# A change to a kernel

A Trainium2 kernel in Tile for eight cores. Each change is traced through the code before it is run; then its result is given, and at the end why.

## The inputs

From the reference program:

~~~python
kernel_name = 'mk_prb_d1_jaxref_r8_713634'
_drawn_inputs = setup_float32
def setup_float32(seed: int=0):
    np.random.seed(seed)
    _w = jnp.asarray
    def _L0_attn_setup():
        import math
        import jax, jax.numpy as jnp
        import numpy as np
        D_MODEL = 128
        N_HEADS = 16
        HEAD_DIM = D_MODEL // N_HEADS
        def build_rope_cache(seq_len, head_dim):
            half = head_dim // 2
            inv_freq = 1.0 / 10000.0 ** (jnp.arange(half, dtype=jnp.float32) / half)
            pos = jnp.arange(seq_len, dtype=jnp.float32)
            angles = jnp.outer(pos, inv_freq)
            return (jnp.cos(angles)[None, None], jnp.sin(angles)[None, None])
        def apply_rope(x, cos, sin):
            half = x.shape[-1] // 2
            x1, x2 = (x[..., :half], x[..., half:])
            return jnp.concatenate((x1 * cos - x2 * sin, x1 * sin + x2 * cos), axis=-1)
        key = jax.random.key(0)
        ks = jax.random.split(key, 5)
        B, S = (2, 256)
        bound = 1.0 / math.sqrt(D_MODEL)
        x = jax.random.normal(ks[0], (B, S, D_MODEL), dtype=jnp.float32)
        qkv_w = jax.random.uniform(ks[1], (3 * D_MODEL, D_MODEL), minval=-bound, maxval=bound, dtype=jnp.float32)
        qkv_b = jax.random.uniform(ks[2], (3 * D_MODEL,), minval=-bound, maxval=bound, dtype=jnp.float32)
        out_w = jax.random.uniform(ks[3], (D_MODEL, D_MODEL), minval=-bound, maxval=bound, dtype=jnp.float32)
        out_b = jax.random.uniform(ks[4], (D_MODEL,), minval=-bound, maxval=bound, dtype=jnp.float32)
        return {'x': x, 'qkv_w': qkv_w, 'qkv_b': qkv_b, 'out_w': out_w, 'out_b': out_b}
    _L0_attn_in = _L0_attn_setup()
    def _L0_ffn_setup():
        import jax, jax.numpy as jnp
        import numpy as np
        TOP_K = 2
        key = jax.random.key(0)
        ks = jax.random.split(key, 6)
        B, S, D, F, E = (2, 256, 128, 512, 8)
        sd = 1.0 / np.sqrt(D)
        sf = 1.0 / np.sqrt(F)
        return {'x': jax.random.normal(ks[0], (B, S, D), jnp.float32), 'gate_w': jax.random.normal(ks[1], (D, E), jnp.float32) * sd, 'w1': jax.random.normal(ks[2], (E, D, F), jnp.float32) * sd, 'b1': jax.random.normal(ks[3], (E, F), jnp.float32) * 0.01, 'w2': jax.random.normal(ks[4], (E, F, D), jnp.float32) * sf, 'b2': jax.random.normal(ks[5], (E, D), jnp.float32) * 0.01}
    _L0_ffn_in = _L0_ffn_setup()
    _d = {'L0_attn_x': _L0_attn_in['x'], 'L0_attn_qkv_w': _L0_attn_in['qkv_w'], 'L0_attn_qkv_b': _L0_attn_in['qkv_b'], 'L0_attn_out_w': _L0_attn_in['out_w'], 'L0_attn_out_b': _L0_attn_in['out_b'], 'L0_ffn_gate_w': _L0_ffn_in['gate_w'], 'L0_ffn_w1': _L0_ffn_in['w1'], 'L0_ffn_b1': _L0_ffn_in['b1'], 'L0_ffn_w2': _L0_ffn_in['w2'], 'L0_ffn_b2': _L0_ffn_in['b2']}
    _x0 = _d['L0_attn_x']
    _d['L0_attn_x'] = jax.random.normal(jax.random.fold_in(jax.random.key(0), 1), (8, 512, 128), dtype=_x0.dtype)
    del _x0
    return _d
def setup_float32(seed=0):
    import zlib
    import numpy as np
    out = dict(_drawn_inputs(seed))
    spreads = {}
    factors = {'L0_ffn_b1': 8.0, 'L0_ffn_b2': 8.0}
    for name, (base, spread) in spreads.items():
        noise = np.random.default_rng([zlib.crc32(name.encode()), seed]).standard_normal(out[name].shape)
        drawn = base * np.exp(spread * noise) if base else spread * noise
        out[name] = jnp.asarray(drawn.astype(out[name].dtype))
    for name, factor in factors.items():
        out[name] = (out[name] * factor).astype(out[name].dtype)
    return out
def setup_inputs():
    return {k: jnp.asarray(v).astype(jnp.bfloat16) for k, v in setup_float32(0).items()}
~~~

## The kernel

This version passes the check below.

~~~python
import numpy as np
import ml_dtypes
from contextlib import ExitStack
from concourse import bass, mybir
from concourse.libnrt import PhysicalAddress, logical_to_physical_core_id
from concourse.replica_groups import get_dma_mask_from_physical
BF = mybir.dt.bfloat16
F32 = mybir.dt.float32
U32 = mybir.dt.uint32
ACT = mybir.ActivationFunctionType
ALU = mybir.AluOpType
ENG = mybir.EngineType
S, D, H, HD = 512, 128, 16, 8
E, F = 8, 512
NT = S // 128
CAP = 56
SAFE = 64.0
BIG = 3.0e38
A_ID, A_CS, A_END = 0, 256, 768
B_TRI, B_HM, B_I8, B_IS, B_CS, B_END = 0, 128, 640, 648, 1160, 1672
def input_shard_spec():
    return {"L0_attn_x": (("core_a", "core_b", "hbm"), None, None)}
def _tables():
    half = HD // 2
    inv = (1.0 / 10000.0 ** (np.arange(half, dtype=np.float32) / half)).astype(np.float32)
    ang = np.outer(np.arange(S, dtype=np.float32), inv)
    cs = np.zeros((128, 2, S), np.float32)
    for p in range(128):
        cs[p, 0] = np.cos(ang[:, p % 4])
        cs[p, 1] = np.sin(ang[:, p % 4]) * (-1.0 if p % 8 < 4 else 1.0)
    a = np.zeros((128, A_END), np.float32)
    a[:, 0:128] = np.eye(128)
    for p in range(128):
        a[p ^ 4, 128 + p] = 1.0
    a[:, A_CS:] = cs[:, :, 0:256].reshape(128, 512)
    b = np.zeros((128, B_END), np.float32)
    k = np.arange(128)[:, None]
    q = np.arange(128)[None, :]
    b[:, B_TRI : B_TRI + 128] = k <= q
    for p in range(128):
        j = (p % 32) // 8
        b[p, B_HM + j * 128 : B_HM + (j + 1) * 128] = 1.0
    b[:, B_I8 : B_I8 + 8] = np.arange(8)
    s = np.arange(1, 65)
    b[:, B_IS : B_IS + 512] = np.repeat(np.where(s <= CAP, s, -1), 8)
    b[:, B_CS:] = cs[:, :, 256:512].reshape(128, 512)
    return a.astype(ml_dtypes.bfloat16), b.astype(ml_dtypes.bfloat16)
def _head_blocks():
    p = np.arange(128)
    return (p[:, None] // HD == p[None, :] // HD).astype(ml_dtypes.bfloat16)
def _phys(logical, node):
    return PhysicalAddress.from_phys(logical_to_physical_core_id(logical, node), node_id=node)
def _to_rank0(arm):
    dst = _phys(arm.logical - arm.logical % 8, arm.node_id_4)
    return dict(
        pid=dst.pnc,
        routing_id=dst.rid,
        dma_engine_mask=get_dma_mask_from_physical(arm.pa.phys, dst.phys),
    )
def kernel(tc, ins, outs):
    nc = tc.nc
    x_d = ins["L0_attn_x"]
    qkvw_d, qkvb_d = ins["L0_attn_qkv_w"], ins["L0_attn_qkv_b"]
    ow_d, ob_d = ins["L0_attn_out_w"], ins["L0_attn_out_b"]
    gw_d = ins["L0_ffn_gate_w"]
    w1_d, b1_d, w2_d, b2_d = ins["L0_ffn_w1"], ins["L0_ffn_b1"], ins["L0_ffn_w2"], ins["L0_ffn_b2"]
    out = outs[0]
    a_np, b_np = _tables()
    a_d = nc.inline_tensor(a_np, name="ctab_a")
    b_d = nc.inline_tensor(b_np, name="ctab_b")
    blk_d = nc.inline_tensor(_head_blocks(), name="cblk")
    z_d = nc.inline_tensor(np.zeros((1, E * F), ml_dtypes.bfloat16), name="czero")
    with ExitStack() as es:
        P = es.enter_context(tc.sbuf_pool(name="per", bufs=1))
        W = es.enter_context(tc.sbuf_pool(name="work", bufs=3))
        PS = es.enter_context(tc.psum_pool(name="ps", bufs=3))
        PM = es.enter_context(tc.psum_pool(name="pm", bufs=2))
        def psS(shape=(128, 2, 512), dt=F32):
            return PS.tile(list(shape), dt, name="psS", tag="psS")
        def psM(shape, dt=F32):
            return PM.tile(shape, dt, name="psM", tag="psM")
        mm = nc.tensor.matmul
        V = nc.vector
        PO = nc.gpsimd
        x_sb = P.tile([128, NT, D], BF, name="x_sb")
        xr = x_d[0, :, :].rearrange("(c p) d -> p c d", p=128)
        ta = P.tile([128, A_END], BF, name="ta")
        tb = P.tile([128, B_END], BF, name="tb")
        wq_sb = P.tile([128, 2, D], BF, name="wq_sb")
        wvo_sb = P.tile([128, 2, D], BF, name="wvo_sb")
        gw_sb = P.tile([128, E], BF, name="gw_sb")
        w1_sb = P.tile([128, E, F], BF, name="w1_sb")
        w2_sb = P.tile([128, E, 4, D], BF, name="w2_sb")
        bq = P.tile([128, D], BF, name="bq")
        wl = P.tile([128, E, F], BF, name="wl")
        w1m = P.tile([128, E, F], BF, name="w1m")
        bo = P.tile([128, D], BF, name="bo")
        warm = P.tile([128, 512], BF, name="warm")
        blk = P.tile([128, 128], BF, name="blk")
        es.enter_context(tc.manual_schedule(engines={ENG.PE, ENG.Activation, ENG.DVE, ENG.SP, ENG.Pool}))
        nc.scalar.preload_act_table_set("natural_log_exp_and_others")
        V.memset(bq[:], 0.0)
        V.memset(warm[:], 0.0)
        nc.sync.dma_start(out=x_sb[:, 0:2, :], in_=xr[:, 0:2, :])
        nc.scalar.dma_start(out=ta[:], in_=a_d[:])
        nc.sync.dma_start(out=wq_sb[:], in_=qkvw_d[0:256, :].rearrange("(t p) d -> p t d", p=128))
        PO.dma_start(out=x_sb[:, 2:4, :], in_=xr[:, 2:4, :])
        nc.sync.dma_start(out=bq[0:6:2, :], in_=qkvb_d[:].rearrange("(t d) -> t d", t=3))
        bsrc = qkvb_d[:].rearrange("(t h f i) -> t h f i", t=3, f=2, i=4)
        bdst = bq[1:5:2, :].rearrange("p (h f i) -> p h f i", f=2, i=4)
        nc.scalar.dma_start(out=bdst[:, :, 0, :], in_=bsrc[0:2, :, 1, :])
        nc.scalar.dma_start(out=bdst[:, :, 1, :], in_=bsrc[0:2, :, 0, :])
        PO.dma_start(out=gw_sb[:], in_=gw_d[:, :])
        nc.sync.dma_start(out=tb[:], in_=b_d[:])
        nc.sync.dma_start(out=wvo_sb[:, 0, :], in_=qkvw_d[256:384, :])
        nc.sync.dma_start(out=wvo_sb[:, 1, :], in_=ow_d[:, :])
        eps = P.tile([128, 1], F32, name="eps")
        V.memset(eps[:], 1e-5)
        V.memset(bo[:], 0.0)
        ones_mat = P.tile([128, 128], BF, name="ones_mat")
        V.memset(ones_mat[:], 1.0)
        vp = P.tile([128, NT, H, 9], BF, name="vp")
        PO.memset(vp[:], 1.0)
        PO.dma_start(out=blk[:], in_=blk_d[:])
        PO.dma_start(out=bo[0:8, :], in_=b2_d[:, :])
        PO.dma_start(out=bo[8:9, :], in_=ob_d[:].unsqueeze(0))
        gatep = P.tile([128, NT, 128], BF, name="gatep")
        PO.memset(gatep[:], 0.0)
        PO.memset(gatep[:, :, 8:9], 1.0)
        nc.sync.dma_start(out=w1_sb[0:127, :, :], in_=w1_d[:, 0:127, :].rearrange("e d f -> d e f"))
        nc.sync.dma_start(out=w1_sb[127:128, :, :], in_=b1_d[:, :].unsqueeze(0))
        nc.sync.dma_start(out=wl[127:128, :, :].rearrange("p e f -> p (e f)"), in_=z_d[:])
        nc.sync.dma_start(out=wl[0:127, :, :], in_=w1_d[:, 127, :].unsqueeze(0).broadcast_to([127, E, F]))
        nc.sync.dma_start(out=w2_sb[:], in_=w2_d[:, :, :].rearrange("e (c f) d -> f e c d", f=128))
        ident = ta[:, 0:128]
        idperm = ta[:, 0:256]
        csA = ta[:, A_CS:A_END].rearrange("p (s n) -> p s n", s=2)
        csB = tb[:, B_CS:B_END].rearrange("p (s n) -> p s n", s=2)
        tri = tb[:, B_TRI : B_TRI + 128]
        hmask = tb[:, B_HM : B_HM + 512].rearrange("p (j n) -> p j n", j=4)
        iota8 = tb[:, B_I8 : B_I8 + 8]
        iotas = tb[:, B_IS : B_IS + 512].rearrange("p (s e) -> p s e", e=8)
        pwarm = psM([128, 512])
        for _ in range(6):
            mm(pwarm[:], lhsT=warm[:, 0:128], rhs=warm[:], start=True, stop=True)
        st6 = P.tile([128, NT, 6], F32, name="st6")
        mv = P.tile([128, NT, 2], F32, name="mv")
        lnv = P.tile([128, NT], F32, name="lnv")
        rstd = P.tile([128, NT], F32, name="rstd")
        xn = P.tile([128, NT, D], BF, name="xn")
        xnT = P.tile([128, S], BF, name="xnT")
        xT = P.tile([128, S], BF, name="xT")
        wqk = P.tile([128, 2, 2, 128], BF, name="wqk")
        wvo = P.tile([128, 2, 128], BF, name="wvo")
        wvT, woT = wvo[:, 0, :], wvo[:, 1, :]
        def stats(c0):
            for c in (c0, c0 + 1):
                V.bn_stats(st6[:, c, :], x_sb[:, c, :])
            for c in (c0, c0 + 1):
                V.bn_aggr(mv[:, c, :], st6[:, c, :])
        def rst(c0):
            nc.scalar.activation(lnv[:, c0 : c0 + 2], mv[:, c0 : c0 + 2, 1], ACT.Ln, bias=eps[:])
            nc.scalar.activation(rstd[:, c0 : c0 + 2], lnv[:, c0 : c0 + 2], ACT.Exp, scale=-0.5)
        def norm(c0):
            for c in (c0, c0 + 1):
                V.tensor_scalar(
                    xn[:, c, :], x_sb[:, c, :], mv[:, c, 0:1], rstd[:, c : c + 1], op0=ALU.subtract, op1=ALU.mult
                )
        def trans(c0, src, dst, copy):
            px = psM([128, 2, 128], BF)
            for c in range(2):
                nc.tensor.transpose(px[:, c, :], src[:, c0 + c, :], ident)
            copy(dst[:, c0 * 128 : c0 * 128 + 256], px[:].rearrange("p c t -> p (c t)"))
        rot = P.tile([128, 2, S], BF, name="rot")
        qm = P.tile([128, 4, S], BF, name="qm")
        kT = rot[:, 1, :]
        def qk_bias(ts, pq4=None):
            if pq4 is None:
                pq4 = psS()[:].rearrange("p t (s n) -> p t s n", s=2)
            for t in ts:
                mm(
                    pq4[:, t, :, :],
                    lhsT=bq[:],
                    rhs=ident[:, 2 * t : 2 * t + 2].unsqueeze(2).broadcast_to([128, 2, 256]),
                    start=True,
                    stop=False,
                    skip_group_check=True,
                )
            return pq4
        def qk(c0, pq4):
            n0 = c0 * 128
            for t in range(2):
                for s in range(2):
                    mm(
                        pq4[:, t, s, :],
                        lhsT=wqk[:, t, s, :],
                        rhs=xnT[:, n0 : n0 + 256],
                        start=False,
                        stop=(s == 1),
                        skip_group_check=True,
                    )
            return pq4
        def rope_mul(c0, pq4, lo, n):
            c = csA if c0 == 0 else csB
            tt = W.tile([128, 2, 2, n], BF, name="tt")
            V.tensor_tensor(
                tt[:],
                pq4[:, :, :, lo : lo + n],
                c[:, :, lo : lo + n].unsqueeze(1).broadcast_to([128, 2, 2, n]),
                op=ALU.mult,
            )
            return tt
        def rope_add(c0, tt, lo, n, mid=lambda: None):
            o = c0 * 128 + lo
            V.tensor_tensor(rot[:, :, o : o + n], tt[:, :, 0, :], tt[:, :, 1, :], op=ALU.add)
            mid()
            V.tensor_tensor(
                qm[:, :, o : o + n],
                rot[:, 0, o : o + n].unsqueeze(1).broadcast_to([128, 4, n]),
                hmask,
                op=ALU.mult,
            )
        def rope(c0, pq4, lo, n):
            rope_add(c0, rope_mul(c0, pq4, lo, n), lo, n)
        def vproj(c0):
            pv = psM([128, 2, 128])
            for c in range(2):
                n0 = (c0 + c) * 128
                mm(pv[:, c, :], lhsT=xnT[:, n0 : n0 + 128], rhs=wvT, start=True, stop=False)
                mm(pv[:, c, :], lhsT=ident[:, 4:5].broadcast_to([128, 128]), rhs=bq[:], start=False, stop=True)
            return pv
        def vcopy(c0, pv):
            V.tensor_copy(vp[:, c0 : c0 + 2, :, 0:8], pv[:].rearrange("p c (h d) -> p c h d", d=8))
        scale = 1.0 / float(np.sqrt(HD))
        aT = P.tile([128, NT, 128], BF, name="aT")
        po_of = {}
        pend = []
        def keep_warm(o, first):
            mm(o, lhsT=warm[:, 0:128], rhs=warm[:, 0 : o.shape[-1]], start=first, stop=first, skip_group_check=True)
        def score_mm(qb, kb, gp):
            ps = psS()
            for gi in range(2):
                g = gp * 2 + gi
                mm(
                    ps[:, gi, :].rearrange("p (j q) -> p j q", j=4),
                    lhsT=kT[32 * g : 32 * g + 32, kb * 128 : (kb + 1) * 128],
                    rhs=qm[32 * g : 32 * g + 32, :, qb * 128 : (qb + 1) * 128],
                    start=True,
                    stop=True,
                )
            return ps
        def expo(qb, kb, gp, ps):
            pT = W.tile([128, 8, 128], BF, name="pT", bufs=8)
            nc.scalar.activation(pT[:], ps[:].rearrange("p g (j q) -> p (g j) q", j=4), ACT.Exp, scale=scale)
            if kb == qb:
                PO.affine_select(
                    pT[:],
                    pT[:],
                    pattern=[[0, 8], [1, 128]],
                    base=0,
                    channel_multiplier=-1,
                    compare_op=ALU.is_ge,
                    fill=0.0,
                )
            pend.append((qb, kb, gp, pT))
        def score(qb, kb, gp):
            expo(qb, kb, gp, score_mm(qb, kb, gp))
        def score2(qb, kb):
            pss = [score_mm(qb, kb, gp) for gp in range(2)]
            for gp in range(2):
                expo(qb, kb, gp, pss[gp])
        def av(n=1, dummies=0):
            for _ in range(n):
                qb, kb, gp, pT = pend.pop(0)
                if qb not in po_of:
                    bank = psM([128, 512])
                    po_of[qb] = [bank[:, 0 : H * 9].rearrange("p (h d) -> p h d", d=9), 0, bank]
                po, done, bank = po_of[qb]
                total = (qb + 1) * 2
                for hh in range(8):
                    mm(
                        po[:, gp * 8 + hh, :],
                        lhsT=pT[:, hh, :],
                        rhs=vp[:, kb, gp * 8 + hh, :],
                        start=(done == 0 and hh == 0),
                        stop=(done == total - 1 and hh == 7),
                        skip_group_check=True,
                    )
                po_of[qb][1] += 1
                for _ in range(dummies):
                    keep_warm(bank[:, 144:512], False)
        def finish(qb):
            po = po_of[qb][0]
            rec = W.tile([128, H], F32, name="rec")
            V.reciprocal(rec[:], po[:, :, 8])
            at = W.tile([128, H, 8], BF, name="at")
            V.tensor_tensor(at[:], po[:, :, 0:8], rec[:].unsqueeze(2).broadcast_to([128, H, 8]), op=ALU.mult)
            return at
        def finish_t(qb, at):
            pat = psM([128, 128], BF)
            nc.tensor.transpose(pat[:], at[:].rearrange("p h d -> p (h d)"), ident)
            V.tensor_copy(aT[:, qb, :], pat[:])
        rs = P.tile([128, 2], BF, name="rs")
        chk = P.tile([1, 4], F32, name="chk")
        flag = P.tile([1, 2], mybir.dt.int32, name="flag")
        limit = (SAFE / ((D + 1) * scale)) ** 2
        def gram():
            pg = psM([128, 2, 128])
            for t in range(2):
                mm(pg[:, t, :], lhsT=wqk[:, t, 0, :], rhs=wqk[:, t, 0, :], start=True, stop=False)
                mm(pg[:, t, :], lhsT=bq[:], rhs=bq[:], start=False, stop=True)
            return pg
        def gram_bound(pg):
            gm = W.tile([128, 2, 128], F32, name="gm", bufs=1)
            V.tensor_tensor(gm[:], pg[:], blk[:].unsqueeze(1).broadcast_to([128, 2, 128]), op=ALU.mult)
            yield
            with nc.allow_low_precision(reason="a bound with a wide margin"):
                V.tensor_reduce(rs[:], gm[:], axis=mybir.AxisListType.X, op=ALU.add, apply_absolute_value=True)
        def check_mm(sel):
            pc = psM([1, 2 * 128 + NT * 8])
            for t in range(2):
                mm(pc[:, t * 128 : (t + 1) * 128], lhsT=rs[:, t : t + 1], rhs=ident, start=True, stop=True)
            mm(pc[:, 256:], lhsT=ones_mat[:, 0:1], rhs=sel[:].rearrange("p c e -> p (c e)"), start=True, stop=True)
            V.tensor_reduce(
                chk[:, 0:2], pc[:, 0:256].rearrange("p (t n) -> p t n", t=2), axis=mybir.AxisListType.X, op=ALU.max
            )
            V.tensor_reduce(chk[:, 2:3], pc[:, 256:], axis=mybir.AxisListType.X, op=ALU.max)
            V.tensor_tensor(chk[:, 3:4], chk[:, 0:1], chk[:, 1:2], op=ALU.mult)
            V.tensor_scalar(flag[:, 1:2], chk[:, 3:4], limit, None, op0=ALU.is_gt)
            V.scalar_tensor_tensor(
                flag[:, 0:1], chk[:, 2:3], CAP + 0.5, flag[:, 1:2], op0=ALU.is_gt, op1=ALU.max
            )
        stats(0)
        rst(0)
        pw = psS()
        trans(0, x_sb, xT, nc.scalar.copy)
        for t in range(2):
            mm(pw[:, 0, t * 256 : (t + 1) * 256], lhsT=wq_sb[:, t, :], rhs=idperm, start=True, stop=True)
        norm(0)
        nc.scalar.copy(wqk[:].rearrange("p t s d -> p (t s d)"), pw[:, 0, :])
        pqA = qk_bias((0,))
        trans(0, xn, xnT, V.tensor_copy)
        qk_bias((1,), pqA)
        stats(2)
        qk(0, pqA)
        rst(2)
        rope(0, pqA, 0, 128)
        for t in range(2):
            mm(pw[:, 1, t * 128 : (t + 1) * 128], lhsT=wvo_sb[:, t, :], rhs=ident, start=True, stop=True)
        nc.scalar.copy(wvo[:].rearrange("p t d -> p (t d)"), pw[:, 1, 0:256])
        trans(2, x_sb, xT, nc.scalar.copy)
        psg = psM([128, 512])
        psg8 = psg[:, 0 : (NT + 1) * 8].rearrange("p (c e) -> p c e", e=8)
        keep_warm(psg[:, 64:512], True)
        keep_warm(psg[:, 64:512], True)
        score2(0, 0)
        norm(2)
        ropeA = rope_mul(0, pqA, 128, 128)
        trans(2, xn, xnT, V.tensor_copy)
        for c in range(NT):
            mm(psg8[:, c, :], lhsT=xT[:, c * 128 : (c + 1) * 128], rhs=gw_sb[:], start=True, stop=True)
        mm(psg8[:, NT, :], lhsT=ones_mat[:], rhs=gw_sb[:], start=True, stop=True)
        lg = P.tile([128, NT, 8], F32, name="lg")
        sgw = P.tile([128, 8], F32, name="sgw")
        rope_add(0, ropeA, 128, 128, lambda: V.tensor_copy(sgw[:], psg8[:, NT, :]))
        pqB = qk_bias((0, 1))
        pvA = vproj(0)
        score2(1, 1)
        qk(2, pqB)
        V.tensor_tensor(
            lg[:],
            sgw[:].unsqueeze(1).broadcast_to([128, NT, 8]),
            mv[:, :, 0:1].broadcast_to([128, NT, 8]),
            op=ALU.mult,
        )
        vcopy(0, pvA)
        V.tensor_tensor(lg[:], psg8[:, 0:NT, :], lg[:], op=ALU.subtract)
        m8 = P.tile([128, NT, 8], F32, name="m8")
        i8 = P.tile([128, NT, 8], U32, name="i8")
        for c in range(NT):
            V.max(m8[:, c, :], lg[:, c, :])
        for c in range(NT):
            V.max_index(i8[:, c, :], m8[:, c, :], lg[:, c, :])
        ropeB0 = rope_mul(2, pqB, 0, 128)
        ropeB1 = rope_mul(2, pqB, 128, 128)
        PO.memset(xn[:, :, 127:128], 1.0)
        dd = P.tile([128, NT], F32, name="dd")
        idf = P.tile([128, NT, 2], F32, name="idf")
        eq = P.tile([128, NT, 2, 8], F32, name="eq")
        sel = P.tile([128, NT, 8], BF, name="sel")
        ed = P.tile([128, NT], F32, name="ed")
        gw12 = P.tile([128, NT, 2], F32, name="gw12")
        pos = P.tile([128, NT, 8], BF, name="pos")
        G = P.tile([128, NT, 64, 8], BF, name="G")
        Gw = P.tile([128, NT, 8, 64], BF, name="Gw")
        xgT = P.tile([128, E, NT, CAP], BF, name="xgT")
        def fold(e, eng=V):
            eng.tensor_tensor(w1m[:, e, :], w1_sb[:, e, :], wl[:, e, :], op=ALU.subtract)
        pvB = vproj(2)
        score(1, 0, 0)
        def diffs():
            V.tensor_tensor(dd[:], m8[:, :, 1], m8[:, :, 0], op=ALU.subtract)
            V.tensor_copy(idf[:], i8[:, :, 0:2])
        rope_add(2, ropeB0, 0, 128, diffs)
        score(1, 0, 1)
        av(2)
        V.tensor_tensor(dd[:], dd[:], rstd[:], op=ALU.mult)
        V.tensor_tensor(
            eq[:],
            iota8.unsqueeze(1).unsqueeze(1).broadcast_to([128, NT, 2, 8]),
            idf[:].unsqueeze(3).broadcast_to([128, NT, 2, 8]),
            op=ALU.is_equal,
        )
        score(2, 2, 0)
        vcopy(2, pvB)
        V.tensor_tensor(sel[:], eq[:, :, 0, :], eq[:, :, 1, :], op=ALU.add)
        nc.scalar.activation(ed[:], dd[:], ACT.Exp)
        fold(0, PO)
        score(2, 2, 1)
        at0 = finish(0)
        pp = psM([128, 32])
        mm(pp[:], lhsT=tri, rhs=sel[:].rearrange("p c e -> p (c e)"), start=True, stop=True)
        V.tensor_tensor(pos[:].rearrange("p c e -> p (c e)"), pp[:], sel[:].rearrange("p c e -> p (c e)"), op=ALU.mult)
        def onehot(c):
            V.tensor_tensor(
                G[:, c, :, :], iotas, pos[:, c, :].unsqueeze(1).broadcast_to([128, 64, 8]), op=ALU.is_equal
            )
        def weigh(eng, c):
            eng.tensor_tensor(
                Gw[:, c, :, :].rearrange("p e s -> p s e"),
                G[:, c, :, :],
                gatep[:, c, 0:8].unsqueeze(1).broadcast_to([128, 64, 8]),
                op=ALU.mult,
            )
        pxg_of = {}
        def gather_mm(c2):
            pxg = pxg_of[c2] = psS()
            for ci in range(2):
                c = c2 * 2 + ci
                mm(
                    pxg[:, ci, 0 : CAP * 8],
                    lhsT=xn[:, c, :],
                    rhs=G[:, c, 0:CAP, :].rearrange("p s e -> p (s e)"),
                    start=True,
                    stop=True,
                )
        def gather_copy(c2):
            V.tensor_copy(
                xgT[:, :, c2 * 2 : c2 * 2 + 2, :].rearrange("p e c s -> p c e s"),
                pxg_of[c2][:, :, 0 : CAP * 8].rearrange("p c (s e) -> p c e s", e=8),
            )
        GT = P.tile([128, NT, 4, 128], BF, name="GT")
        gT = P.tile([128, NT, 128], BF, name="gT")
        ysb = P.tile([128, 4, NT, D], BF, name="ysb")
        hT = P.tile([128, E, 4 * NT * CAP + 8], BF, name="hT")
        PO.memset(hT[:, :, 4 * NT * CAP :], 0.0)
        def all_experts(x_add, pos):
            gres = P.tile([128, NT, 8], F32, name="gres")
            V.tensor_scalar(gres[:], pos[:], CAP + 0.5, None, op0=ALU.is_gt)
            V.tensor_tensor(gres[:], gres[:], gatep[:, :, 0:8], op=ALU.mult)
            V.memset(x_add[:], 0.0)
            xa = P.tile([128, S], BF, name="xa")
            px = psM([128, NT, 128], BF)
            for c in range(NT):
                nc.tensor.transpose(px[:, c, :], xn[:, c, :], ident)
            V.tensor_copy(xa[:], px[:].rearrange("p c t -> p (c t)"))
            hs = P.tile([128, 4, S], BF, name="hs")
            w1c = w1m[:].rearrange("p e (f n) -> p (e f) n", f=4)
            with tc.For_i(0, E, 1) as e:
                with tc.For_i(0, 4, 1) as f:
                    ph = psS()
                    mm(ph[:, 0, :], lhsT=w1c[:, bass.ds(e * 4 + f, 1), :], rhs=xa[:], start=True, stop=True)
                    nc.scalar.activation(hs[:, bass.ds(f, 1), :], ph[:, 0:1, :], ACT.Gelu)
                with tc.For_i(0, NT, 1) as c:
                    py = psM([128, D])
                    for f in range(4):
                        mm(
                            py[:],
                            lhsT=hs[:, f, bass.ds(c * 128, 128)],
                            rhs=w2_sb[:, bass.ds(e, 1), f, :],
                            start=(f == 0),
                            stop=(f == 3),
                        )
                    yg = W.tile([128, 1, D], F32, name="yg", bufs=2)
                    V.tensor_tensor(
                        yg[:],
                        py[:].unsqueeze(1),
                        gres[:, bass.ds(c, 1), bass.ds(e, 1)].broadcast_to([128, 1, D]),
                        op=ALU.mult,
                    )
                    V.tensor_tensor(x_add[:, bass.ds(c, 1), :], x_add[:, bass.ds(c, 1), :], yg[:], op=ALU.add)
            V.tensor_tensor(x_sb[:], x_sb[:], x_add[:], op=ALU.add)
        def safe_attention(x_add):
            neg = P.tile([128, 128], BF, name="neg")
            V.tensor_scalar(neg[:], tri, -1.0, BIG, op0=ALU.add, op1=ALU.mult)
            cm = P.tile([128, NT, S], BF, name="cm")
            V.memset(cm[:], -BIG)
            pn = psM([128, 128], BF)
            nc.tensor.transpose(pn[:], neg[:], ident)
            for qb in range(NT):
                V.tensor_copy(cm[:, qb, qb * 128 : (qb + 1) * 128], pn[:])
                if qb:
                    V.memset(cm[:, qb, 0 : qb * 128], 0.0)
            qh = P.tile([128, S], BF, name="qh")
            asl = P.tile([128, NT, H, HD], BF, name="asl")
            hcol = blk[:].rearrange("p (h d) -> p h d", d=HD)
            with tc.For_i(0, H, 1) as h:
                V.tensor_tensor(qh[:], rot[:, 0, :], hcol[:, bass.ds(h, 1), 0].broadcast_to([128, S]), op=ALU.mult)
                with tc.For_i(0, NT, 1) as qb:
                    sc = psS()
                    mm(sc[:, 0, :], lhsT=qh[:, bass.ds(qb * 128, 128)], rhs=kT, start=True, stop=True)
                    ss = W.tile([128, 1, S], F32, name="ss", bufs=2)
                    V.tensor_tensor(ss[:], sc[:, 0:1, :], cm[:, bass.ds(qb, 1), :], op=ALU.add)
                    nm = W.tile([128, 2], F32, name="nm", bufs=2)
                    V.tensor_reduce(nm[:, 0:1], ss[:], axis=mybir.AxisListType.XY, op=ALU.max)
                    V.tensor_scalar(nm[:, 0:1], nm[:, 0:1], -scale, None, op0=ALU.mult)
                    pe = W.tile([128, NT, 128], BF, name="pe", bufs=2)
                    nc.scalar.activation(
                        pe[:].rearrange("p c n -> p (c n)"), ss[:, 0, :], ACT.Exp, scale=scale, bias=nm[:, 0:1]
                    )
                    pt = psM([128, NT, 128], BF)
                    for c in range(NT):
                        nc.tensor.transpose(pt[:, c, :], pe[:, c, :], ident)
                    pts = W.tile([128, NT, 128], BF, name="pts", bufs=2)
                    V.tensor_copy(pts[:], pt[:])
                    po = psM([128, 9])
                    for c in range(NT):
                        mm(
                            po[:],
                            lhsT=pts[:, c, :],
                            rhs=vp[:, c, bass.ds(h, 1), :],
                            start=(c == 0),
                            stop=(c == NT - 1),
                        )
                    V.reciprocal(nm[:, 1:2], po[:, 8:9])
                    V.tensor_tensor(
                        asl[:, bass.ds(qb, 1), bass.ds(h, 1), :].rearrange("p a b d -> p (a b) d"),
                        po[:, 0:8].unsqueeze(1),
                        nm[:, 1:2].unsqueeze(2).broadcast_to([128, 1, 8]),
                        op=ALU.mult,
                    )
            for qb in range(NT):
                pt = psM([128, 128], BF)
                nc.tensor.transpose(pt[:], asl[:, qb, :, :].rearrange("p h d -> p (h d)"), ident)
                V.tensor_copy(qh[:, qb * 128 : (qb + 1) * 128], pt[:])
                pf = psM([128, D])
                mm(pf[:], lhsT=qh[:, qb * 128 : (qb + 1) * 128], rhs=woT, start=True, stop=True)
                V.tensor_tensor(x_sb[:, qb, :], pf[:], x_sb[:, qb, :], op=ALU.add)
            V.memset(aT[:, 0:3, :], 0.0)
            V.memset(vp[:, :, :, 0:8], 0.0)
            V.memset(qm[:, :, 384:512], 0.0)
        def up(e):
            ph = psS()
            phr = ph[:].rearrange("p a (f n) -> p (a f) n", f=2)[:, :, 0 : NT * CAP]
            for fc in range(4):
                mm(
                    phr[:, fc, :],
                    lhsT=w1m[:, e, fc * 128 : (fc + 1) * 128],
                    rhs=xgT[:, e, :, :].rearrange("p c s -> p (c s)"),
                    start=True,
                    stop=True,
                )
            nc.scalar.activation(
                hT[:, e, 0 : 4 * NT * CAP].rearrange("p (f n) -> p f n", f=4), phr, ACT.Gelu
            )
        def down(e2, cp):
            py = psM([128, 2, D])
            for ci in range(2):
                c = cp * 2 + ci
                for fc in range(4):
                    for p in range(2):
                        lo = fc * NT * CAP + c * CAP
                        mm(
                            py[p * 64 : p * 64 + 64, ci, :],
                            lhsT=hT[:, e2 * 2 + p, lo : lo + 64],
                            rhs=w2_sb[:, e2 * 2 + p, fc, :],
                            start=(fc == 0),
                            stop=(fc == 3),
                        )
            V.tensor_copy(ysb[:, e2, cp * 2 : cp * 2 + 2, :], py[:])
        def scat(cp):
            pgt = psM([128, 2, 4, 128], BF)
            for ci in range(2):
                c = cp * 2 + ci
                for e2 in range(4):
                    nc.tensor.transpose(
                        pgt[:, ci, e2, :], Gw[:, c, 2 * e2 : 2 * e2 + 2, :].rearrange("p e s -> p (e s)"), ident
                    )
            V.tensor_copy(GT[:, cp * 2 : cp * 2 + 2, :, :], pgt[:])
        score(2, 0, 0)
        av(2)
        onehot(0)
        V.tensor_scalar(dd[:], ed[:], 1.0, None, op0=ALU.add)
        onehot(1)
        V.reciprocal(gw12[:, :, 0], dd[:])
        score(2, 0, 1)
        gather_mm(0)
        onehot(2)
        V.tensor_tensor(gw12[:, :, 1], gw12[:, :, 0], ed[:], op=ALU.mult)
        onehot(3)
        V.tensor_tensor(eq[:], eq[:], gw12[:].unsqueeze(3).broadcast_to([128, NT, 2, 8]), op=ALU.mult)
        gather_copy(0)
        V.tensor_tensor(gatep[:, :, 0:8], eq[:, :, 0, :], eq[:, :, 1, :], op=ALU.add)
        av(2)
        score2(2, 1)
        fold(1, PO)
        weigh(PO, 0)
        weigh(PO, 1)
        fold(6, PO)
        fold(7, PO)
        weigh(PO, 2)
        weigh(PO, 3)
        gather_mm(1)
        at1 = finish(1)
        finish_t(0, at0)
        pd = psM([128, 512])
        for _ in range(3):
            keep_warm(pd[:], True)
        gather_copy(1)
        finish_t(1, at1)
        keep_warm(pd[:], True)
        fold(2)
        up(0)
        pg = gram()
        rope_add(2, ropeB1, 128, 128)
        fold(3)
        bound = gram_bound(pg)
        next(bound)
        up(1)
        av(2)
        fold(4)
        for _ in bound:
            pass
        up(2)
        check_mm(sel)
        av(2)
        fold(5)
        up(3)
        av(2)
        at2 = finish(2)
        scat(0)
        up(4)
        finish_t(2, at2)
        pgg = psM([128, NT, 128], BF)
        for c in range(NT):
            nc.tensor.transpose(pgg[:, c, :], gatep[:, c, :], ident)
        V.tensor_copy(gT[:], pgg[:])
        up(5)
        down(0, 0)
        up(6)
        down(0, 1)
        up(7)
        need = nc.values_load(
            flag[0:1, 0:1], min_val=0, max_val=1, skip_runtime_bounds_check_because="written as a comparison result"
        )
        with tc.If(need > 0):
            x_add = P.tile([128, NT, D], F32, name="x_add")
            unsafe = nc.values_load(
                flag[0:1, 1:2], min_val=0, max_val=1, skip_runtime_bounds_check_because="written as a comparison result"
            )
            all_experts(x_add, pos)
            with tc.If(unsafe > 0):
                safe_attention(x_add)
        down(1, 0)
        down(1, 1)
        score2(3, 3)
        down(2, 0)
        down(2, 1)
        score2(3, 0)
        down(3, 0)
        down(3, 1)
        res = P.tile([128, NT, D], BF, name="res")
        acc3 = P.tile([128, D], F32, name="acc3")
        def combine(c):
            pf = psM([128, D])
            mm(pf[:], lhsT=gT[:, c, :], rhs=bo[:], start=True, stop=False)
            if c < 3:
                mm(pf[:], lhsT=aT[:, c, :], rhs=woT, start=False, stop=False)
            for e2 in range(4):
                mm(pf[:], lhsT=GT[:, c, e2, :], rhs=ysb[:, e2, c, :], start=False, stop=(e2 == 3))
            V.tensor_tensor(res[:, c, :] if c < 3 else acc3[:], pf[:], x_sb[:, c, :], op=ALU.add)
        combine(0)
        score2(3, 1)
        combine(1)
        scat(1)
        av(2)
        score2(3, 2)
        combine(2)
        combine(3)
        av(5)
        av(1)
        at3 = finish(3)
        finish_t(3, at3)
        pf = psM([128, D])
        mm(pf[:], lhsT=aT[:, 3, :], rhs=woT, start=True, stop=True)
        V.tensor_tensor(res[:, 3, :], pf[:], acc3[:], op=ALU.add)
        gath = P.tile([128, 8, NT, D], BF, name="gath")
        od = out[:, :, :].rearrange("b (c p) d -> p b c d", p=128)
        with tc.collective(replica_groups=[list(range(8))], shared_outs=[gath[:]], sems=NT) as cc:
            for arm in tc.SwitchCoreId([ENG.Pool, ENG.SP], n=128):
                r = arm.logical % 8
                if r != 0:
                    for qb in range(NT):
                        cc.remote_dma(gath[:, r, qb, :], res[:, qb, :], remote_sem=cc.sems[qb], **_to_rank0(arm))
                else:
                    cc.wait_entry_barrier(synchronizes=[])
                    n = 0
                    for s in range(1, 8):
                        sp = _phys(arm.logical + s, arm.node_id_4)
                        n += bin(get_dma_mask_from_physical(sp.phys, arm.pa.phys)).count("1")
                    for qb in range(NT):
                        nc.sync.dma_start(out=od[:, 0, qb, :], in_=res[:, qb, :])
                        cc.wait_inc(cc.sems[qb], n, acquire=[gath[:, 1:8, qb, :]])
                        nc.sync.dma_start(out=od[:, 1:8, qb, :], in_=gath[:, 1:8, qb, :])
~~~

## The check

Each version is built for the chip and then run in the instruction-level simulator with its race detector on. The run must end, and the outputs must be finite and agree with the reference within bounds. A version can fail by a data race, a semaphore race, a deadlock, NaN or inf, wrong values, a read of memory that it has not written, or a refusal by the build. The simulator fills memory that was never written with NaN and refuses most reads of bytes that still belong to an earlier tile. Tile gives a tile its slot at its first write; tiles of one tag take their slots in the order in which the code first writes them, while other ready work may be reordered; a deadlock over slots is found when the kernel is built.

## Change 1, to the kernel above

~~~diff
--- before.py
+++ after.py
@@ -427,27 +427,25 @@
             )
         def weigh(eng, c):
             eng.tensor_tensor(
-                Gw[:, c, :, :].rearrange("p e s -> p s e"),
-                G[:, c, :, :],
-                gatep[:, c, 0:8].unsqueeze(1).broadcast_to([128, 64, 8]),
+                Gw[:, c, :, :],
+                G[:, c, :, :].rearrange("p s e -> p e s"),
+                gatep[:, c, 0:8].unsqueeze(2).broadcast_to([128, 8, 64]),
                 op=ALU.mult,
             )
         pxg_of = {}
-        def gather_mm(c2):
-            pxg = pxg_of[c2] = psS()
-            for ci in range(2):
-                c = c2 * 2 + ci
-                mm(
-                    pxg[:, ci, 0 : CAP * 8],
-                    lhsT=xn[:, c, :],
-                    rhs=G[:, c, 0:CAP, :].rearrange("p s e -> p (s e)"),
-                    start=True,
-                    stop=True,
-                )
-        def gather_copy(c2):
+        def gather_mm(c):
+            pxg = pxg_of[c] = psM([128, 64 * 8])
+            mm(
+                pxg[:, 0 : CAP * 8],
+                lhsT=xn[:, c, :],
+                rhs=G[:, c, 0:CAP, :].rearrange("p s e -> p (s e)"),
+                start=True,
+                stop=True,
+            )
+        def gather_copy(c):
             V.tensor_copy(
-                xgT[:, :, c2 * 2 : c2 * 2 + 2, :].rearrange("p e c s -> p c e s"),
-                pxg_of[c2][:, :, 0 : CAP * 8].rearrange("p c (s e) -> p c e s", e=8),
+                xgT[:, :, c, :].rearrange("p e s -> p s e"),
+                pxg_of[c][:, 0 : CAP * 8].rearrange("p (s e) -> p s e", e=8),
             )
         GT = P.tile([128, NT, 4, 128], BF, name="GT")
         gT = P.tile([128, NT, 128], BF, name="gT")
@@ -590,66 +588,69 @@
         score(2, 0, 0)
         av(2)
         onehot(0)
+        gather_mm(0)
         V.tensor_scalar(dd[:], ed[:], 1.0, None, op0=ALU.add)
         onehot(1)
         V.reciprocal(gw12[:, :, 0], dd[:])
+        gather_copy(0)
+        V.tensor_tensor(gw12[:, :, 1], gw12[:, :, 0], ed[:], op=ALU.mult)
         score(2, 0, 1)
-        gather_mm(0)
+        gather_mm(1)
         onehot(2)
-        V.tensor_tensor(gw12[:, :, 1], gw12[:, :, 0], ed[:], op=ALU.mult)
-        onehot(3)
         V.tensor_tensor(eq[:], eq[:], gw12[:].unsqueeze(3).broadcast_to([128, NT, 2, 8]), op=ALU.mult)
-        gather_copy(0)
+        gather_copy(1)
         V.tensor_tensor(gatep[:, :, 0:8], eq[:, :, 0, :], eq[:, :, 1, :], op=ALU.add)
         av(2)
+        gather_mm(2)
+        onehot(3)
+        at1 = finish(1)
+        gather_copy(2)
+        gather_mm(3)
         score2(2, 1)
         fold(1, PO)
-        weigh(PO, 0)
-        weigh(PO, 1)
-        fold(6, PO)
-        fold(7, PO)
-        weigh(PO, 2)
-        weigh(PO, 3)
-        gather_mm(1)
-        at1 = finish(1)
+        for c in range(NT):
+            weigh(PO, c)
+        gather_copy(3)
         finish_t(0, at0)
+        fold(2)
+        finish_t(1, at1)
+        up(0)
+        fold(3)
+        av(2)
+        rope_add(2, ropeB1, 128, 128)
+        up(1)
         pd = psM([128, 512])
-        for _ in range(3):
+        for _ in range(2):
             keep_warm(pd[:], True)
-        gather_copy(1)
-        finish_t(1, at1)
-        keep_warm(pd[:], True)
-        fold(2)
-        up(0)
         pg = gram()
-        rope_add(2, ropeB1, 128, 128)
-        fold(3)
+        fold(4)
         bound = gram_bound(pg)
         next(bound)
-        up(1)
-        av(2)
-        fold(4)
+        up(2)
+        av(1)
+        fold(5)
         for _ in bound:
             pass
-        up(2)
+        keep_warm(pd[:], True)
+        av(2)
+        up(3)
         check_mm(sel)
-        av(2)
-        fold(5)
-        up(3)
-        av(2)
+        av(1)
+        fold(6)
+        up(4)
+        fold(7)
         at2 = finish(2)
-        scat(0)
-        up(4)
-        finish_t(2, at2)
         pgg = psM([128, NT, 128], BF)
         for c in range(NT):
             nc.tensor.transpose(pgg[:, c, :], gatep[:, c, :], ident)
         V.tensor_copy(gT[:], pgg[:])
         up(5)
+        finish_t(2, at2)
         down(0, 0)
         up(6)
+        scat(0)
+        up(7)
         down(0, 1)
-        up(7)
         need = nc.values_load(
             flag[0:1, 0:1], min_val=0, max_val=1, skip_runtime_bounds_check_because="written as a comparison result"
         )
~~~

### Trace

1. Hunks in diff order.
- `weigh`: same product, with output `Gw[:, c]` iterated in (e, s) order, `G[:, c]` viewed as "p e s", and `gatep` broadcast on its last dim.
- `gather_mm(c)`: one chunk per call, with `pxg` moved from tag psS (2 banks, 3 slots) to tag psM (1 bank, 2 slots), shape [128, 512] F32.
- `gather_copy(c)`: writes `xgT[:, :, c, :]` from one chunk.
- Body: four gathers interleaved with `onehot`; `finish(1)` moved earlier; folds 6 and 7 move from Pool to Vector; `up(0)`, an `av(2)`, `rope_add(2, ropeB1, ...)` and `up(1)` now precede `pd`; the `av` calls are split 2, 1, 2, 1; the last `keep_warm(pd[:], True)` moves after `gram()`; `scat(0)`, `finish_t(2, at2)` and the pgg block are reordered.

2. `weigh`. Are the shapes equal? The output is [128, 8, 64], the `G` view is [128, 8, 64], and `gatep[:, c, 0:8].unsqueeze(2)` broadcasts to [128, 8, 64]. All operands are SBUF bf16 on Pool, with partitions in dim 0. `gatep` is written by Vector in `V.tensor_tensor(gatep[:, :, 0:8], ...)`, still before the loop, and `onehot(3)` is also earlier. The values are unchanged.

3. `gather_mm(c)`. The output has CAP*8 = 448 fp32 = 1792 bytes, inside one 2 KiB bank. `gather_copy` views 448 columns as [128, 56, 8] and writes `xgT[:, :, c, :]` as [128, 56, 8]. Every chunk 0..3 is copied before `up(0)`: copies 0, 1, 2, then 3 after the weigh loop. `gather_mm(2)` reads `G[:, 2]`, written by `onehot(2)` earlier; `gather_mm(3)` follows `onehot(3)`. No unwritten read arises here.

4. The new load on tag psM needs a count of its two slots. First the queue `pend`, in append order: (0,0,0), (0,0,1), (1,1,0), (1,1,1), (1,0,0), (1,0,1), (2,2,0), (2,2,1), (2,0,0), (2,0,1), (2,1,0), (2,1,1). The first `av(2)`, after `score(1, 0, 1)`, pops the two entries of qb 0. `at0 = finish(0)` ends that bank, and `pp` ends with the `pos` product.

5. Changed region, psM occupants by hand.
- `av(2)` pops (1,1,0) and (1,1,1): bank po_1 opens. One slot is held.
- `gather_mm(0)`: pxg0 takes the other slot; `gather_copy(0)` frees it.
- `gather_mm(1)`: pxg1 reuses it. `gather_copy(1)` on Vector follows `onehot(2)` and the `eq` product, neither of which waits on later PE work.
- `av(2)` pops (1,0,0) and (1,0,1); po_1 has its 4 entries.
- `gather_mm(2)`: pxg2 takes the slot of pxg1. `finish(1)` then reads po_1, and `gather_copy(2)` reads pxg2.
- `gather_mm(3)`: a slot is free from po_1 or pxg2. `gather_copy(3)` follows the Vector work; PE does not need another psM slot before `finish_t(0, at0)`.
- `finish_t(0, at0)` and `finish_t(1, at1)`: each pat is freed by its own copy.
So far no more than two are alive at once.

6. Next stretch: `up(0)` uses psS. Then `fold(3)` and `av(2)`. Which entries come out? Six have been popped, so (2,2,0) and (2,2,1) are next, and `if qb not in po_of` opens `bank = psM([128, 512])` for po_2. Its total is (2+1)*2 = 6 and its last accesses are the two reads in `at2 = finish(2)`. At this point 2 of 6 are done. po_2 holds one slot until far below.

7. Then `pd = psM([128, 512])` is written by two `keep_warm(pd[:], True)`. It takes the second slot. Its remaining access is the single `keep_warm(pd[:], True)` that now stands after `for _ in bound: pass`. A tile is released only after all its accessors, so pd holds its slot until that matmul.

8. Then `pg = gram()`, whose first write is `mm(pg[:, t, :], lhsT=wqk[:, t, 0, :], ...)`. Which psM slot can it get? One is po_2, which needs four more `av` entries and `finish(2)`, all after `gram()`. The other is pd, whose last write is a PE instruction after `gram()`. The line `tc.manual_schedule(engines={ENG.PE, ...})` puts PE, with the other four engines, in the written order, so the later `keep_warm` cannot be moved in front of the gram matmuls. The gram matmul waits for pd's release, and the release waits for a matmul behind it on the same queue. That is a cycle independent of timing.

9. Does anything let pg share a bank? The pool is `PM = ... psum_pool(name="pm", bufs=2)` and all `psM` calls carry `tag="psM"`. The psS pool has 3 slots of 2 banks, 6 banks; with 2 here all 8 banks are used. No third slot exists. In the earlier order pd's last `keep_warm` came before `gram()`, and po_2 opened only after `pg`, so there the count stayed at two; both protections are removed.

10. Remaining places. `check_mm(sel)` after the moved `keep_warm` would find pd released, so only `gram` is caught. The splits 2+1+2+1 give 6 entries before `finish(2)`, so po_2 is complete there. Folds 6 and 7 precede `up(6)` and `up(7)` on Vector. `up(0)` reads `w1m[:, 0]` from `fold(0, PO)`, written earlier. `rope_add(2, ropeB1, ...)` precedes `score2(3, 3)`, its first user of the upper columns, and `tt` has 3 slots with no new `tt` tile between. `scat(0)` follows all four weighs and precedes `combine(0)`. `pT` peaks at 7 of 8 slots. No other fault appears.

11. Weighing: the arithmetic of the gather and of `weigh` keeps its values. The one fault is the third simultaneous psM tile at `gram()`, with po_2 and pd both unreleasable before it in PE order. It holds on every schedule that respects the manual order, and would be found while the kernel is built, before any value is computed. The small remaining doubt is whether the builder would let the dependency-free `keep_warm` move ahead; the printed manual schedule speaks against that. The forecast is a deadlock over slots.

Verdict before the run: it deadlocks (chance of passing: 4 in 100).

### Result

The version deadlocked.

~~~text
concourse.bass_interp.DeadlockException: Deadlock detected!
Tile psM_496 (needed by I-497, InstMatmult from kernel.py::310) is waiting for a slot of tag 'psM' (without tag= or offset=, a tile's tag is its name) of pool 'pm' (bufs=2); all of that tag's slots are held by psM_468, psM_493.
If the tiles on a line above must be live at the same time, raise bufs= for their tag or give some of them another tag.
Core 0, ins I-498, InstMatmult from kernel.py::311 deadlocked waiting for instruction I-497, InstMatmult from kernel.py::310 to start in instruction I-498
Core 0, ins I-499, InstMatmult from kernel.py::310 deadlocked waiting for instruction I-498, InstMatmult from kernel.py::311 to start in instruction I-499
Core 0, ins I-500, InstMatmult from kernel.py::311 deadlocked waiting for instruction I-499, InstMatmult from kernel.py::310 to start in instruction I-500
Core 0, ins I-500, InstMatmult from kernel.py::311 deadlocked waiting for instruction I-498, InstMatmult from kernel.py::311 to start in instruction I-500
Core 0, ins I-503, InstTensorTensor from kernel.py::315 deadlocked waiting for instruction I-498, InstMatmult from kernel.py::311 to complete in instruction I-503
Core 0, ins I-503, InstTensorTensor from kernel.py::315 deadlocked waiting for instruction I-500, InstMatmult from kernel.py::311 to complete in instruction I-503
Core 0, ins I-505, InstMatmult from kernel.py::554 deadlocked waiting for instruction I-500, InstMatmult from kernel.py::311 to start in instruction I-505
Core 0, ins I-506, InstMatmult from kernel.py::554 deadlocked waiting for instruction I-505, InstMatmult from kernel.py::554 to start in instruction I-506
Core 0, ins I-507, InstMatmult from kernel.py::554 deadlocked waiting for instruction I-505, InstMatmult from kernel.py::554 to start in instruction I-507
Core 0, ins I-507, InstMatmult from kernel.py::554 deadlocked waiting for instruction I-506, InstMatmult from concourse/ke
~~~

## Trying a fix

Steps 7 and 8 found this fault. The message ties to them: psM_496 is `pg`, first written by I-497 in `gram()`, and the holders psM_468 and psM_493 are likely po_2's bank and `pd`. The late `keep_warm` needs a tile of its own.

~~~diff
--- before.py
+++ after.py
@@ -632,4 +632,5 @@
         for _ in bound:
             pass
+        pd = psM([128, 512])
         keep_warm(pd[:], True)
         av(2)
~~~

The first `pd` ends before `gram()`, so `pg` takes its slot beside po_2. The new `pd` waits only for the Vector product that reads `pg`, which needs no later PE work, and it ends with its single matmul, before `check_mm(sel)`. The count stays at two. The remaining risk is a second fault behind the deadlock; a recount of the psM tiles, folds, `av` calls and `pT` tiles shows none. Chance of passing: 92 in 100.

The patched version passed the check.

The run confirms the forecast: with one fresh `pd` tile for the late `keep_warm`, the change builds and passes, though the patched version was not run on a chip. The patch cures the fault for the check and undoes no line of the change. That matmul, and the PE work written behind it, now waits until the `gm` product has read `pg`. The code shows no other place to mend.

## Why change 1 failed

The rule that decides the case comes from the message: a tile waits until a slot of its tag is free. The order of the matmuls, which closes the cycle, comes from `tc.manual_schedule` in the code. Before the change, `gram()` was protected twice: the last `keep_warm(pd[:], True)` stood in front of it, and po_2 opened only at the `av(2)` after `up(1)`. The patched version restores the first protection with a tile of its own.

On a chip. The build stops while the instructions are being ordered, so no program exists and nothing reaches a chip.

The trace in hindsight. The forecast of the trace was right, and by the real cause. Steps 6 to 8 decided it.

Step 10 is false in "`score2(3, 3)`, its first user of the upper columns": `safe_attention`, inside the `tc.If` printed before it, reads `rot[:, 0, :]` and `kT` over all 512 columns. The order still holds, since `rope_add(2, ropeB1, 128, 128)` comes before both.

The doubt of step 11, whether the builder could move the late `keep_warm` ahead, is settled: it did not. The patched version also bears out the finding that only `gram()` was caught, since nothing else failed once its slot was free.

To carry over. When matmul helpers are reordered under a manual schedule, list the live tiles of each tag at every first write, and check that some slot can be released without waiting for that write, as an access behind it on the same engine must wait; a warm-up tile with one late use counts as live throughout.
